# A change to a kernel

A Trainium2 kernel in raw Bass. Each change is traced through the code before it is run; then its result is given, and at the end why.

## The kernel

This version passes the check below.

~~~python
from contextlib import ExitStack
import concourse.bass as bass
from concourse import mybir
ALU = mybir.AluOpType
ACT = mybir.ActivationFunctionType
F32 = mybir.dt.float32
I32 = mybir.dt.int32
P = 128
GROUPS = 4
COLS = P // GROUPS
def fm_kernel(nc, index, value, value_t, emb, w1, b1, w2, b2, out):
    fields, batch = value_t.shape
    rows, dim = emb.shape
    vocab = rows // fields
    hidden = w1.shape[1]
    per = P // fields
    blocks = batch // P
    quads = P // (GROUPS * per)
    gathers = index.shape[1]
    in_block = quads * GROUPS
    halves = hidden // 512
    pairs = 2
    pair_arrived = 16 * GROUPS // pairs
    assert per * quads == COLS and gathers == blocks * in_block and dim <= 512
    with ExitStack() as ctx:
        def sb(name, shape, dt=F32):
            return ctx.enter_context(nc.sbuf_tensor(name, shape, dt))
        def psum(name, shape):
            return ctx.enter_context(nc.psum_tensor(name, shape, F32))
        def sem(name):
            return ctx.enter_context(nc.semaphore(name))
        index_raw = sb("index_raw", [P, gathers], I32)
        index_wrap = sb("index_wrap", [P, gathers])
        index_rows = sb("index_rows", [P, gathers], I32)
        values = sb("values", [P, 2, gathers])
        first_row = sb("first_row", [P, 1])
        last_row = sb("last_row", [P, 1])
        own_row = sb("own_row", [P, per])
        ones = sb("ones", [P, 1])
        weights = sb("weights", [P, 2, quads, GROUPS, COLS])
        gathered = sb("gathered", [P, quads, GROUPS, dim])
        weighted = sb("weighted", [P, GROUPS + halves + 1, 512])
        w2_all = sb("w2_all", [P, dim + hidden])
        w1_b1 = sb("w1_b1", [fields + 1, hidden])
        value_rows = sb("value_rows", [fields + 1, batch])
        sum_squared = sb("sum_squared", [P, 512])
        norms = sb("norms", [P, quads, GROUPS])
        norms_scaled = sb("norms_scaled", [P, quads, GROUPS])
        norms_spread = sb("norms_spread", [P, GROUPS, quads, per])
        parts = sb("parts", [P, 2 + halves])
        partial = sb("partial", [P, 1])
        y = sb("y", [P, blocks])
        squares = psum("squares", [P, GROUPS, 512])
        sum_ps = psum("sum_ps", [P, 512])
        hidden_ps = psum("hidden_ps", [P, halves, 512])
        norm_ps = psum("norm_ps", [P, 512])
        first_loaded = sem("first_loaded")
        index_loaded = sem("index_loaded")
        values_loaded = sem("values_loaded")
        w1_loaded = sem("w1_loaded")
        w2_loaded = sem("w2_loaded")
        rows_known = sem("rows_known")
        setup = sem("setup")
        index_ready = sem("index_ready")
        weights_ready = sem("weights_ready")
        fetched = [[sem(f"fetched{s}_{half}") for half in range(pairs)] for s in range(quads)]
        squared = sem("squared")
        normed = sem("normed")
        summed = sem("summed")
        sum_squared_ready = sem("sum_squared_ready")
        sum_squared_used = sem("sum_squared_used")
        ones_ready = sem("ones_ready")
        hidden_ready = sem("hidden_ready")
        hidden_used = sem("hidden_used")
        scaled = sem("scaled")
        spread_ready = sem("spread_ready")
        norm_ready = sem("norm_ready")
        partial_ready = sem("partial_ready")
        y_ready = sem("y_ready")
        stored = sem("stored")
        block = ctx.enter_context(nc.Block())
        @block.sync
        def _(sp):
            sp.dma_start(index_raw[:, 0:in_block], index[:, 0:in_block]).then_inc(first_loaded, 16)
            sp.dma_start(values[:, 0], value).then_inc(values_loaded, 16)
            sp.dma_start(index_raw[:, in_block:gathers], index[:, in_block:]
                         ).then_inc(index_loaded, 16)
            sp.dma_start(w2_all[:], w2.rearrange("n o -> o n").to_broadcast([P, dim + hidden])
                         ).then_inc(w2_loaded, 16)
            sp.dma_start(parts[:, 1 + halves:], b2.to_broadcast([P, 1])).then_inc(w2_loaded, 16)
            by_block = out.rearrange("(c p) o -> p (c o)", p=P)
            for i in range(blocks):
                sp.wait_ge(y_ready, i + 1)
                sp.dma_start(by_block[:, i:i + 1], y[:, i:i + 1]).then_inc(stored, 16)
            sp.wait_ge(stored, 16 * blocks)
        @block.gpsimd
        def _(pool):
            for b in range(per):
                nc.gpsimd.iota(first_row[b * fields:(b + 1) * fields, :], [[0, 1]], base=0,
                               channel_multiplier=vocab,
                               allow_small_or_imprecise_dtypes=True).then_inc(rows_known, 1)
            for i in range(blocks):
                if i < 2:
                    pool.wait_ge(index_ready, i + 1)
                for s in range(quads):
                    if i > 0:
                        pool.wait_ge(squared, ((i - 1) * quads + s + 1) * pairs)
                        pool.wait_ge(summed, (i - 1) * quads + s + 1)
                    for j in range(GROUPS):
                        g = i * in_block + s * GROUPS + j
                        nc.gpsimd.indirect_dma_start(
                            out=gathered[:, s, j, :], out_offset=None, in_=emb,
                            in_offset=bass.IndirectOffsetOnAxis(ap=index_rows[:, g:g + 1], axis=0),
                        ).then_inc(fetched[s][j // pairs], 16)
        @block.scalar
        def _(act):
            act.dma_start(w1_b1[0:fields, :], w1).then_inc(w1_loaded, 16)
            act.dma_start(w1_b1[fields:fields + 1, :], b1).then_inc(w1_loaded, 16)
            act.dma_start(value_rows[0:fields, :], value_t).then_inc(w1_loaded, 16)
            for i in range(blocks):
                for s in range(quads):
                    for half in range(pairs):
                        pair = slice(pairs * half, pairs * half + pairs)
                        act.wait_ge(fetched[s][half], (i + 1) * pair_arrived)
                        if i + s > 0:
                            act.wait_ge(normed, (i * quads + s - 1) * GROUPS + pairs * (half + 1))
                        nc.scalar.activation(squares[:, pair, 0:dim],
                                             gathered[:, s, pair], ACT.Square).then_inc(squared, 1)
                act.wait_ge(summed, (i + 1) * quads)
                if i > 0:
                    act.wait_ge(sum_squared_used, i)
                nc.scalar.activation(sum_squared[:, 0:dim], sum_ps[:, 0:dim],
                                     ACT.Square).then_inc(sum_squared_ready, 1)
        @block.tensor
        def _(pe):
            def sum_norms(i):
                pe.wait_ge(spread_ready, i + 1)
                if i > 0:
                    pe.wait_ge(y_ready, i)
                nc.tensor.matmul(norm_ps[:, 0:1], norms_spread[:], ones[:], start=True, stop=True
                                 ).then_inc(norm_ready, 1)
            pe.wait_ge(w1_loaded, 48)
            for i in range(blocks):
                pe.wait_ge(weights_ready, i + 1)
                for s in range(quads):
                    for half in range(pairs):
                        pe.wait_ge(fetched[s][half], (i + 1) * pair_arrived)
                    if s == 0 and i > 0:
                        pe.wait_ge(sum_squared_ready, i)
                    for j in range(GROUPS):
                        last = nc.tensor.matmul(sum_ps[j * COLS:(j + 1) * COLS, 0:dim],
                                                weights[:, i % 2, s, j, :], gathered[:, s, j, :],
                                                start=(s == 0), stop=(s == quads - 1),
                                                tile_position=(0, j * COLS))
                    last.then_inc(summed, 1)
                    if s == 0 and i > 0:
                        sum_norms(i - 1)
                    if s == 2:
                        if i == 0:
                            pe.wait_ge(ones_ready, 1)
                        else:
                            pe.wait_ge(hidden_used, i * halves)
                        for h in range(halves):
                            last = nc.tensor.matmul(hidden_ps[:, h, :], value_rows[:, i * P:(i + 1) * P],
                                                    w1_b1[:, h * 512:(h + 1) * 512],
                                                    start=True, stop=True)
                        last.then_inc(hidden_ready, 1)
            sum_norms(blocks - 1)
        @block.vector
        def _(dve):
            done = [0]
            def step(instruction):
                done[0] += 1
                instruction.then_inc(setup, 1)
                dve.wait_ge(setup, done[0])
            def rows_of(columns):
                step(nc.vector.tensor_scalar(index_wrap[:, columns], index_raw[:, columns], 0.0,
                                             float(vocab), ALU.is_lt, ALU.mult))
                step(nc.vector.scalar_tensor_tensor(
                    index_wrap[:, columns], index_wrap[:, columns], first_row[:],
                    index_raw[:, columns], ALU.add, ALU.add))
                nc.vector.tensor_scalar(index_rows[:, columns], index_wrap[:, columns], first_row[:],
                                        last_row[:], ALU.max, ALU.min).then_inc(index_ready, 1)
            def refill_weights(i):
                for s in range(quads):
                    at = slice(i * in_block + s * GROUPS, i * in_block + (s + 1) * GROUPS)
                    last = nc.vector.tensor_tensor(
                        weights[:, i % 2, s, :, s * per:(s + 1) * per],
                        values[:, 0, at].unsqueeze(2).to_broadcast([P, GROUPS, per]),
                        own_row[:].unsqueeze(1).to_broadcast([P, GROUPS, per]), ALU.mult)
                last.then_inc(weights_ready, 1)
            def finish(i):
                dve.wait_ge(norm_ready, i + 1)
                nc.vector.tensor_tensor(y[:, i:i + 1], partial[:], norm_ps[:, 0:1], ALU.add
                                        ).then_inc(y_ready, 1)
            dve.wait_ge(rows_known, per)
            step(nc.vector.tensor_scalar(last_row[:], first_row[:], float(vocab - 1), None, ALU.add))
            dve.wait_ge(first_loaded, 16)
            rows_of(slice(0, in_block))
            nc.vector.memset(weights[:], 0.0)
            nc.vector.memset(ones[:], 1.0)
            step(nc.vector.memset(own_row[:], 0.0))
            for b in range(per):
                last = nc.vector.memset(own_row[b * fields:(b + 1) * fields, b:b + 1], 1.0)
            step(last)
            dve.wait_ge(values_loaded, 16)
            refill_weights(0)
            step(nc.vector.tensor_tensor(values[:, 1], values[:, 0], values[:, 0], ALU.mult))
            dve.wait_ge(index_loaded, 16)
            rows_of(slice(in_block, gathers))
            dve.wait_ge(w1_loaded, 48)
            nc.vector.memset(value_rows[fields:fields + 1, :], 1.0).then_inc(ones_ready, 1)
            dve.wait_ge(w2_loaded, 32)
            for i in range(blocks):
                for s in range(quads):
                    for j in range(GROUPS):
                        if j % pairs == 0:
                            dve.wait_ge(squared, (i * quads + s) * pairs + j // pairs + 1)
                        nc.vector.scalar_tensor_tensor(
                            weighted[:, j, 0:dim], squares[:, j, 0:dim], -0.5, w2_all[:, 0:dim],
                            ALU.mult, ALU.mult, accum_out=norms[:, s, j:j + 1]).then_inc(normed, 1)
                    if s == 1 and i > 0:
                        finish(i - 1)
                    if s == 3 and i + 1 < blocks:
                        dve.wait_ge(summed, i * quads + 1)
                        refill_weights(i + 1)
                    if s == 4:
                        dve.wait_ge(hidden_ready, i + 1)
                        for h in range(halves):
                            nc.vector.scalar_tensor_tensor(
                                weighted[:, GROUPS + h, :], hidden_ps[:, h, :], 0.0,
                                w2_all[:, dim + h * 512:dim + (h + 1) * 512], ALU.max, ALU.mult,
                                accum_out=parts[:, 1 + h:2 + h]).then_inc(hidden_used, 1)
                dve.wait_ge(normed, (i + 1) * in_block)
                nc.vector.tensor_tensor(
                    norms_scaled[:].rearrange("p s j -> p (s j)"),
                    norms[:].rearrange("p s j -> p (s j)"),
                    values[:, 1, i * in_block:(i + 1) * in_block], ALU.mult).then_inc(scaled, 1)
                dve.wait_ge(scaled, i + 1)
                nc.vector.tensor_tensor(
                    norms_spread[:],
                    norms_scaled[:].rearrange("p s j -> p j s").unsqueeze(3).to_broadcast(
                        [P, GROUPS, quads, per]),
                    own_row[:].unsqueeze(1).unsqueeze(1).to_broadcast([P, GROUPS, quads, per]),
                    ALU.mult).then_inc(spread_ready, 1)
                dve.wait_ge(sum_squared_ready, i + 1)
                nc.vector.scalar_tensor_tensor(
                    weighted[:, GROUPS + halves, 0:dim], sum_squared[:, 0:dim], 0.5, w2_all[:, 0:dim],
                    ALU.mult, ALU.mult, accum_out=parts[:, 0:1]).then_inc(sum_squared_used, 1)
                dve.wait_ge(sum_squared_used, i + 1)
                dve.wait_ge(hidden_used, (i + 1) * halves)
                nc.vector.tensor_reduce(partial[:], parts[:], mybir.AxisListType.X, ALU.add
                                        ).then_inc(partial_ready, 1)
            dve.wait_ge(partial_ready, blocks)
            finish(blocks - 1)
def kernel(r_xv, r_xi, L0_rec_emb, L0_rec_W1, L0_rec_b1, L0_rec_W2, L0_rec_b2):
    import numpy as np
    import concourse.bacc as bacc
    from concourse.bass_utils import run_bass_kernel_spmd
    batch, fields = r_xv.shape
    per = P // fields
    quads = COLS // per
    def by_gather(a):
        a = np.asarray(a).reshape(batch // P, GROUPS, quads, per, fields)
        return np.ascontiguousarray(a.transpose(3, 4, 0, 2, 1).reshape(P, -1))
    emb = np.asarray(L0_rec_emb)
    arrays = {
        "index": by_gather(r_xi),
        "value": by_gather(r_xv),
        "value_t": np.ascontiguousarray(np.asarray(r_xv).T),
        "emb": emb.reshape(-1, emb.shape[2]),
        "w1": np.asarray(L0_rec_W1),
        "b1": np.asarray(L0_rec_b1).reshape(1, -1),
        "w2": np.asarray(L0_rec_W2),
        "b2": np.asarray(L0_rec_b2).reshape(1, 1),
    }
    nc = bacc.Bacc("TRN2", target_bir_lowering=False, num_devices=1)
    args = [nc.dram_tensor(n, a.shape, mybir.dt.from_np(a.dtype), kind="ExternalInput").ap()
            for n, a in arrays.items()]
    out = nc.dram_tensor("out", (batch, 1), F32, kind="ExternalOutput").ap()
    fm_kernel(nc, *args, out)
    return run_bass_kernel_spmd(nc, [arrays], core_ids=[0]).results[0]["out"]
~~~

## The check

Each version is built for the chip and then run in the instruction-level simulator with its race detector on. The run must end, and the outputs must be finite and agree with the reference within bounds. A version can fail by a data race, a semaphore race, a deadlock, NaN or inf, wrong values, a read of memory that it has not written, or a refusal by the build. The simulator fills memory that was never written with NaN and refuses most reads of bytes that still belong to an earlier tile. The race detector takes semaphore waits and drains, with what follows from them, as order. Queue order serves between TensorE's matmuls and transposes, except in the row-tile case below; on another engine it does not order a compute instruction's write after an earlier compute instruction's read, whatever the distance. It also counts as data races, when nothing orders them, two engines on one PSUM bank and 32-partition quadrant, reads included; two matmuls from different row tiles of one tiling mode into one bank and quadrant; and two Pool instructions in which different Q7 cores both read or both write the same 16 partitions, the cores being counted from each operand's start partition. A wait on an engine's compute instruction covers its earlier compute instructions. Most reads of SBUF or PSUM bytes last written under another tensor's name are refused, padding included.

## Change 1, to the kernel above

~~~diff
--- before.py
+++ after.py
@@ -50,6 +50,9 @@
         parts = sb("parts", [P, 2 + halves])
         partial = sb("partial", [P, 1])
         y = sb("y", [P, blocks])
+        column_less_row = sb("column_less_row", [P, P])
+        identity = sb("identity", [P, P])
+        y_rows = sb("y_rows", [blocks, P])
         squares = psum("squares", [P, GROUPS, 512])
         sum_ps = psum("sum_ps", [P, 512])
         hidden_ps = psum("hidden_ps", [P, halves, 512])
@@ -77,6 +80,9 @@
         norm_ready = sem("norm_ready")
         partial_ready = sem("partial_ready")
         y_ready = sem("y_ready")
+        identity_ready = sem("identity_ready")
+        y_turned = sem("y_turned")
+        y_rows_ready = sem("y_rows_ready")
         stored = sem("stored")
         block = ctx.enter_context(nc.Block())
         @block.sync
@@ -88,17 +94,18 @@
             sp.dma_start(w2_all[:], w2.rearrange("n o -> o n").to_broadcast([P, dim + hidden])
                          ).then_inc(w2_loaded, 16)
             sp.dma_start(parts[:, 1 + halves:], b2.to_broadcast([P, 1])).then_inc(w2_loaded, 16)
-            by_block = out.rearrange("(c p) o -> p (c o)", p=P)
-            for i in range(blocks):
-                sp.wait_ge(y_ready, i + 1)
-                sp.dma_start(by_block[:, i:i + 1], y[:, i:i + 1]).then_inc(stored, 16)
-            sp.wait_ge(stored, 16 * blocks)
+            sp.wait_ge(y_rows_ready, 1)
+            sp.dma_start(out.rearrange("(c p) o -> c (p o)", p=P), y_rows[:]).then_inc(stored, 16)
+            sp.wait_ge(stored, 16)
         @block.gpsimd
         def _(pool):
             for b in range(per):
                 nc.gpsimd.iota(first_row[b * fields:(b + 1) * fields, :], [[0, 1]], base=0,
                                channel_multiplier=vocab,
                                allow_small_or_imprecise_dtypes=True).then_inc(rows_known, 1)
+            pool.wait_ge(rows_known, per)
+            nc.gpsimd.iota(column_less_row[:], [[1, P]], base=0, channel_multiplier=-1,
+                           allow_small_or_imprecise_dtypes=True).then_inc(rows_known, 1)
             for i in range(blocks):
                 if i < 2:
                     pool.wait_ge(index_ready, i + 1)
@@ -166,6 +173,10 @@
                                                     start=True, stop=True)
                         last.then_inc(hidden_ready, 1)
             sum_norms(blocks - 1)
+            pe.wait_ge(identity_ready, 1)
+            pe.wait_ge(y_ready, blocks)
+            nc.tensor.matmul(norm_ps[0:blocks, P:2 * P], y[:], identity[:], start=True, stop=True
+                             ).then_inc(y_turned, 1)
         @block.vector
         def _(dve):
             done = [0]
@@ -208,6 +219,9 @@
             step(nc.vector.tensor_tensor(values[:, 1], values[:, 0], values[:, 0], ALU.mult))
             dve.wait_ge(index_loaded, 16)
             rows_of(slice(in_block, gathers))
+            dve.wait_ge(rows_known, per + 1)
+            nc.vector.tensor_scalar(identity[:], column_less_row[:], 0.0, None, ALU.is_equal
+                                    ).then_inc(identity_ready, 1)
             dve.wait_ge(w1_loaded, 48)
             nc.vector.memset(value_rows[fields:fields + 1, :], 1.0).then_inc(ones_ready, 1)
             dve.wait_ge(w2_loaded, 32)
@@ -253,6 +267,8 @@
                                         ).then_inc(partial_ready, 1)
             dve.wait_ge(partial_ready, blocks)
             finish(blocks - 1)
+            dve.wait_ge(y_turned, 1)
+            nc.vector.tensor_copy(y_rows[:], norm_ps[0:blocks, P:2 * P]).then_inc(y_rows_ready, 1)
 def kernel(r_xv, r_xi, L0_rec_emb, L0_rec_W1, L0_rec_b1, L0_rec_W2, L0_rec_b2):
     import numpy as np
     import concourse.bacc as bacc
~~~

### Trace

1. The diff, hunk by hunk.
   - SBUF: adds `column_less_row` [128,128], `identity` [128,128] and `y_rows` [blocks,128], all F32.
   - Semaphores: adds `identity_ready`, `y_turned` and `y_rows_ready`.
   - SP: the per-block stores of `y[:, i:i+1]` and their waits on `y_ready` go; one store of `y_rows` remains, with `stored` reaching 16.
   - Pool: a wait `rows_known >= per`, then one more increment by an iota into `column_less_row`.
   - PE: a closing matmul from `y` and `identity` into `norm_ps[0:blocks, P:2*P]`.
   - DVE before the loop: a wait `rows_known >= per + 1`, then `is_equal` into `identity`.
   - DVE at the end: a wait on `y_turned`, then a copy from `norm_ps` to `y_rows`.

2. Space. Each new tensor takes 128 * 4 = 512 bytes per partition, 1.5 KiB in all. The exact total depends on unprinted shapes, but the growth is small. PSUM gains no tensor: `norm_ps` is [128,512] F32, one 2 KiB bank, and columns 128 to 255 are bytes 512 to 1023 of it. The matmul output stays in one bank.

3. Pool iota. Could different Q7 cores collide? Take fields = 32, per = 4 as an example. The earlier iotas start at partitions 0, 32, 64, 96, so each one's share is counted from its own start. The new one starts at 0 and spans all 128, so core 2 would serve partitions 32-47, which core 0 served in the second iota. The Trainium skill's GPSIMD page says consecutive Pool instructions are no barrier between cores and asks for a completion semaphore wait. `pool.wait_ge(rows_known, per)` stands exactly between them. The buffers differ too. The line closes it for any per.

4. Semaphore `rows_known`. DVE waits first for per, then for per + 1. Can the first wait be met by the wrong increments? The new iota cannot start until all per increments have landed, so value per always means those per iotas, and per + 1 adds only the new one. A DVE that arrives late sees per + 1 and has the same facts. Both waits are unambiguous. The Pool wait on its own earlier increments cannot hang, since those iotas depend on nothing.

5. Contents. Pattern `[[1, P]]`, base 0, multiplier -1 gives column - partition: row 0 has 0..127, row 127 has -127..0, exact in F32. `tensor_scalar(identity, column_less_row, 0.0, None, ALU.is_equal)` gives 1.0 on the diagonal and 0.0 elsewhere. Both operands start at partition 0 in SBUF. The form with second operand None and one op also appears for `last_row`. Every byte of `column_less_row` is written under that name before the read, ordered by the per + 1 wait.

6. Neighbours of that DVE instruction. Before it comes the last part of `rows_of`, which writes `index_rows`; after it comes the memset of `value_rows`. None shares bytes with `identity`. `ones_ready` and `index_ready` counts are unchanged: `index_ready` still reaches 2, the first on columns 0:in_block, the second on the rest. The `setup` counter is not touched, because the new instruction is not a `step`.

7. PE matmul shapes. `y[:]` is stationary, K = 128 and M = blocks; `identity[:]` is moving, K = 128 and N = 128. The output is [blocks,128], matching `norm_ps[0:blocks, P:2*P]`. Value: out[c, p] = sum over k of y[k,c] * I[k,p] = y[p,c]. Both operands are F32. A finite y times zero adds nothing, so no NaN arises unless y had one. Blocks must be at most 128 and the output starts at partition 0, which is a legal column tile.

8. Reads of `y`. Who has written all its columns? `finish(i)` writes column i and increments `y_ready`, once per block: in-loop for 0 .. blocks-2 at s == 1 of the next block, and once after the loop for blocks-1. The new `pe.wait_ge(y_ready, blocks)` requires all of them. First trip: value 1 after `finish(0)`; middle: value i + 1; last: value blocks. `sum_norms(i)` still waits for `y_ready >= i`, whose incrementer is untouched.

9. Bank of `norm_ps`. The new write has `start=True`, which per the Trainium skill's PSUM page clears bits over the bank and the written quadrants, but not data. Is anything still accumulating or read there? The last `sum_norms(blocks - 1)` is one complete group in column 0, and its only reader is `finish(blocks - 1)`. That reader increments `y_ready` to blocks, and PE waits for it, so the DVE read and the PE write cannot overlap. PE after PE into that bank is in queue order, with both matmuls spanning K = 128, hence no second row tile. ACT never names `norm_ps`.

10. Final DVE copy. It waits for `y_turned >= 1`, carried by the matmul itself, so the data has landed. One PSUM input, F32 to SBUF F32, shape [blocks,128] on both sides. No PE instruction follows. The matmul wrote all blocks * 128 elements read.

11. Cycle check at the end: DVE `finish(blocks-1)` needs `norm_ready` = blocks, given by PE's `sum_norms(blocks-1)`, which comes before PE's new waits. PE then needs `y_ready` = blocks, which DVE supplies before it blocks on `y_turned`. `identity_ready` is given before the DVE loop. SP waits for `y_rows_ready` last. Each link points backwards, leaving no cycle.

12. Removed SP waits. Did the stores order anything else? `y` is written once per column and `stored` was waited on by SP alone. SP's loads are issued before the new wait, in the same order. Nothing depended on the removed waits.

13. In-loop `finish(i-1)` reads `partial` from the same engine. At s == 1 the wait on `squared` rests on ACT's wait for `normed` at i*quads*GROUPS + 2 or more, an instruction of block i after the reduce, so the reduce is complete. SP's removed work has no part in that chain.

14. Output layout. Old: out[c*128 + p] = y[p,c]. New: `"(c p) o -> c (p o)"` is [blocks,128] with element (c,p) at c*128 + p, and `y_rows[c,p]` = y[p,c]. They agree. The last dimension is contiguous, the DMA reads SBUF partitions from dim 0, and SP waits for the copy and then for `stored` at 16.

15. Weighing. No fault was found. The riskiest new access is the matmul into the bank that `finish` reads; `pe.wait_ge(y_ready, blocks)` closes it, and `pool.wait_ge(rows_known, per)` closes the Q7 question. A residual doubt is an unseen builder rule on the small-M F32 matmul. The forecast is that the version will pass.

Verdict before the run: it passes the check (chance of passing: 93 in 100).

### Result

The version passed the check. It also gave the right result on a Trainium2 chip.

## Why change 1 passed

A near version failed with a data race:

~~~text
RaceCondition: Serialization hazard (Pool instruction with Q7 core 0 writing SBUF partitions 32-47 then Pool instruction with Q7 core 2 writing SBUF partitions 32-47): the earlier instruction is Pool instruction #7 and engine Pool is only synchronized with Pool instructions through #4 when the current instruction issues; two Q7 cores both reading, or both writing, the same 16 SBUF partitions at the same time can corrupt data and hang the Pool engine (seen on trn2 hardware). Make the Pool engine wait for the earlier instruction's completion before it issues the current one.
Earlier instruction:
[cut]
~~~

From that version to this one:

~~~diff
--- before.py
+++ after.py
@@ -104,4 +104,5 @@
                                channel_multiplier=vocab,
                                allow_small_or_imprecise_dtypes=True).then_inc(rows_known, 1)
+            pool.wait_ge(rows_known, per)
             nc.gpsimd.iota(column_less_row[:], [[1, P]], base=0, channel_multiplier=-1,
                            allow_small_or_imprecise_dtypes=True).then_inc(rows_known, 1)
~~~

The easiest place to break is the Pool queue. `by_gather` and the assertion `per * quads == COLS` tie the shapes together. The loop's `s == 4` branch must run for the hidden parts, which fits fields = 32, per = 4, quads = 8. The four iotas into `first_row` then start at partitions 0, 32, 64 and 96. Q7 cores are counted from each start, so core 0 writes partitions 32-47 in the second one. The added iota into `column_less_row[:]` starts at 0 and spans 128 partitions, so core 2 writes 32-47.

The near version lacked only `pool.wait_ge(rows_known, per)`. Its message names exactly that clash: core 0, then core 2, both writing 32-47, with Pool not synchronized with the earlier instruction. The second `first_row` iota and the new iota are the likely pair, since the message does not name the tensors. That the buffers differ does not help, because the hazard lies in two cores using the same partitions.

The rule comes from the message, and the GPSIMD page supports it: consecutive Pool instructions are no barrier between cores. With the line, all per increments have landed before the new iota issues. The version passed the simulator and separately gave the right result on a chip. The near version on a chip: not run.

The trace in hindsight. The forecast was right. Step 3 decided it: it took fields = 32 as an example, placed core 0 and core 2 on partitions 32-47, and closed the clash with `pool.wait_ge(rows_known, per)`. The near version's message names the same cores and partitions. Step 4 rightly adds that value per always means those per iotas, and per + 1 adds only the new one. The residual doubt in step 15 about an unseen builder rule on the small-M F32 matmul was a guess; the build accepted it, and the chip run gave the right result.

To carry over. When a Pool instruction spanning many partitions is added after Pool instructions that start at other partitions, count the Q7 cores from each operand's start and look for a completion wait between them, even when the buffers differ.
